# A change to a kernel

A Trainium2 kernel in raw Bass. Each change is traced through the code before it is run; then its result is given, and at the end why.

## The inputs

From the reference program:

~~~python
kernel_name = 'mk_decoder_postln_d2_seqx_r8_c8c1a5'
~~~

The reference program's inputs, by name, type and shape:

~~~text
x: float32 [8, 128, 128]
ctx_768: float32 [8, 120, 96]
L0_attn_W_qkv: float32 [768, 128]
L0_attn_W_proj: float32 [128, 256]
L0_attn_lambda_q1: float32 [8]
L0_attn_lambda_q2: float32 [8]
L0_attn_lambda_k1: float32 [8]
L0_attn_lambda_k2: float32 [8]
L0_xattn_Wq: float32 [128, 128]
L0_xattn_bq: float32 [128]
L0_xattn_Wk: float32 [96, 128]
L0_xattn_bk: float32 [128]
L0_xattn_Wv: float32 [96, 128]
L0_xattn_bv: float32 [128]
L0_ffn_router_w: float32 [128, 8]
L0_ffn_w1: float32 [8, 128, 512]
L0_ffn_w2: float32 [8, 512, 128]
L1_attn_Wqkv: float32 [16, 128, 24]
L1_attn_bqkv: float32 [16, 24]
L1_attn_Wout: float32 [128, 128]
L1_attn_bout: float32 [128]
L1_xattn_w_q: float32 [128, 1024]
L1_xattn_w_kv: float32 [96, 2048]
L1_xattn_w_out: float32 [1024, 128]
L1_xattn_b_out: float32 [128]
L1_ffn_router_w: float32 [128, 16]
L1_ffn_router_b: float32 [16]
L1_ffn_w1: float32 [16, 128, 256]
L1_ffn_b1: float32 [16, 256]
L1_ffn_w2: float32 [16, 256, 128]
L1_ffn_b2: float32 [16, 128]
~~~

## The kernel

This version passes the check below. Parts that the changes do not touch are left out, as marked.

~~~python
from contextlib import ExitStack
import numpy as np
import concourse.bass as bass
from concourse import mybir
F32 = mybir.dt.float32
BF16 = mybir.dt.bfloat16
F32R = mybir.dt.float32r
I32 = mybir.dt.int32
ALU = mybir.AluOpType
ACT = mybir.ActivationFunctionType
AX = mybir.AxisListType
P = 128
B = 8
T = B * P
HALF = T // 2
L = 120
CD = 96
NH = 16
HD = 8
XD = 64
PAIRS = NH // 2
# ... lines 22 to 25 left out
F1 = 256 // P
# ... lines 27 to 37 left out
BANK_M0, BANK_M1, BANK_S, BANK_T, BANK_O = 0, 1, 2, 4, 6
BANK_V, BANK_M = 6, 7
BANK_PART = (BANK_M0, BANK_M1, BANK_O, BANK_O + 1)
C_ID, C_TRI, C_COSQ, C_SINQ, C_COSK, C_SINK, C_CS, C_CT = (P * n for n in range(8))
# ... lines 42 to 78 left out
        self.order, self.at = order, {use: p for p, use in enumerate(order)}
# ... lines 80 to 97 left out
def decoder_kernel(nc, d, out):
    with ExitStack() as ctx:
# ... lines 100 to 107 left out
        xres = sb("xres", [P, B, P])
        racc = sb("racc", [P, B, P])
        xT = sb("xT", [P, T])
# ... lines 111 to 121 left out
        w1a = sb("w1a", [P, E0, F0 * P])
        w2a = sb("w2a", [P, E0, F0, P])
        before = w2a[:].rearrange("p e f n -> p (e f n)")
# ... lines 125 to 148 left out
        sm = sb("sm", [P, 12, 128])
# ... lines 150 to 172 left out
        otall = area(0, PAIRS, T)
# ... lines 174 to 178 left out
        def keys_E(n, half):
# ... lines 180 to 182 left out
            if n < AHEAD_KEYS:
                at = 2 * (n - 4) + half
# ... lines 185 to 199 left out
        ROW = 4 * HALF
        KEYS = PIECES * P * ROW
        stacks = nc.dram_tensor("stacks", [2 * KEYS], F32, kind="Internal")
        ident = con[:, C_ID:C_ID + P]
        fill = onesb[:].unsqueeze(1).to_broadcast([P, 4, P])
        def bank(n, k=1):
            return ps[:, n, :] if k == 1 else ps[:, n:n + k, :].rearrange("p a b -> p (a b)")
        def tiles(ap, n, w):
            return ap[:, 0:n * w].rearrange("p (a b) -> p a b", b=w)
        maxima_bank = bank(BANK_M)[:, 0:P]
        def pair_of(turns, kind, v, h):
            first = turns.first_bank(kind, v, h)
# ... lines 212 to 216 left out
        def half_of(ap, half):
            return ap[:, 4 * half:4 * half + 4, :]
        def early(n, k):
            return isinstance(n, int) and n < k
# ... lines 221 to 257 left out
        ln_var, ln_rstd, ln_out, ln_tp, ln_xT = (sem("ln_" + n) for n in ("var", "rstd", "out", "tp", "xT"))
# ... lines 259 to 266 left out
        f_xin, f_xinc, f_up, f_gelu, f_dn, f_ehi, f_erest, f_emid, f_epart, f_y, f_r = (
            sem("f_" + n) for n in ("xin", "xinc", "up", "gelu", "dn", "ehi", "erest", "emid", "epart", "y", "r"))
# ... lines 269 to 273 left out
        woE = oT[:, 0:4, :, :].rearrange("p a b c -> p (a b) c")
        g_w1, g_w2 = ([sem(f"g_{n}_{k}") for k in range(2)] for n in ("w1", "w2"))
        g_log, g_sub, g_exp, g_c, g_ct, g_ctc, g_b2, g_up, g_gelu, g_dn, g_acc, g_out = (
            sem("g_" + n) for n in ("log", "sub", "exp", "c", "ct", "ctc", "b2", "up", "gelu", "dn", "acc", "out"))
        block = ctx.enter_context(nc.Block())
        @block.sync
        def _(sp):
# ... lines 281 to 284 left out
            load(xT[:, HALF:T], d["xT"][:, HALF:T], ld_h)
# ... lines 286 to 293 left out
            load(xres[:], d["x"], ld_l)
# ... lines 295 to 302 left out
            def load_stacks(a, v, count):
                c, m, half = place(v, count)
                at = 4 * HD * m * ROW + (2 * c + half) * HALF
                slot, signal = v % RING, a.stack[v % RING]
                sp.dma_start(keys_of[slot].bitcast(F32), bass.AP(stacks, KEYS + 4 * HD * m * ROW + at, [[ROW, 8 * HD], [0, 2], [1, HALF]])
                             ).then_inc(signal, 16)
                for p in range(PIECES):
                    sp.dma_start(queries_of[slot][p:P:2, :].bitcast(F32), bass.AP(stacks, p * P * ROW + at, [[ROW, 4 * HD], [0, 2], [1, HALF]])
                                 ).then_inc(signal, 16)
            def heads(a, first, count, total):
                for v in range(first, first + count):
# ... lines 314 to 349 left out
            load(wkL, d["wkE"][:, AHEAD_KEYS * P:PAIRS * P], e_wv)
            for p, (queries, keys) in enumerate(((D.hi, D.hi), (D.qlo, D.klo))):
# ... lines 352 to 354 left out
                sp.dma_start(bass.AP(stacks, KEYS + p * ROW, [[2 * ROW, PAIRS * HD], [T, 2], [1, T]]), rope[:, 3 - p, :]
                             ).then_inc(D.kept, 16)
            sp.wait_ge(D.kept, 16 * 4)
            heads(D, 0, PAIRS, PAIRS)
# ... lines 359 to 363 left out
            sp.dma_start(woE, d["woE"]).then_inc(e_wo, 16)
            with sp.Fori(0, PAIRS // 2 - 1) as i:
                pair = [sp.snap(i * 2 + (u + 2)) for u in range(2)]
                projected = [sp.snap(i * 4 + 2 * (u + 1)) for u in range(2)]
                for u in range(2):
                    sp.wait_ge(e_q, projected[u])
                    weights(pair[u], u)
            def up_weights(e, slot):
                sp.dma_start(w1s[:, slot, :], d["w1b"][bass.ds(e, 1), :, :]).then_inc(g_w1[slot], 16)
                sp.dma_start(b1s[:, slot, :], d["b1"][bass.ds(e, 1), :, :]).then_inc(g_w1[slot], 16)
            def down_weights(e, slot):
                sp.dma_start(w2s[:, slot, :, :], d["w2b"][bass.ds(e, 1), :, :, :]).then_inc(g_w2[slot], 16)
            for e in range(2):
                up_weights(e, e)
                down_weights(e, e)
            with sp.Fori(0, E1 // 2 - 1) as i:
                nxt = [sp.snap(i * 2 + (u + 2)) for u in range(2)]
                done = [sp.snap(i * 8 + 4 * (u + 1)) for u in range(2)]
                used = [sp.snap(i * 4 + 2 * (u + 1)) for u in range(2)]
                for u in range(2):
                    sp.wait_ge(g_gelu, done[u])
                    up_weights(nxt[u], u)
                    sp.wait_ge(g_dn, used[u])
                    down_weights(nxt[u], u)
            for half in range(2):
                sp.wait_ge(ln_out, 2 * 5 + half + 1)
                sp.dma_start(out[:, 4 * half:4 * half + 4, :], xres[:, 4 * half:4 * half + 4, :]).then_inc(g_out, 16)
            sp.wait_ge(g_out, 32)
        @block.gpsimd
        def _(pool):
            for n, (tile, value) in enumerate((
                    (onesb[:], 1.0), (one[:], 1.0), (mhalf[:], -0.5), (vB[:, :, P:P + 1], 1.0), (vs[:], 0.0),
                    (vs[:, :, :, 16:17], 1.0))):
                nc.gpsimd.memset(tile, value).then_inc(fixed, 1)
                pool.wait_ge(fixed, n + 1)
            pch = Chain(pool, pchain)
            def sum_rotary(n, turn):
                pool.wait_ge(A.mul, turn)
                nc.gpsimd.tensor_tensor(rope[:, 2 * n, :], rope[:, 2 * n, :], rope[:, 2 * n + 1, :],
                                        ALU.subtract if n % 2 == 0 else ALU.add).then_inc(A.full, 1)
# ... lines 404 to 407 left out
            def values(a, v, count):
                c, m, half = place(v, count)
                wide = 16 if a is A else 8
                at = 64 * m + (0 if a is A else 8 * c)
                tiles_of = vall[:, 4 * half:4 * half + 4, 64 * m:64 * m + 64].rearrange("p b (j d) -> p j b d", j=4)
                if a is D:
# ... lines 414 to 419 left out
            def add_outputs(v):
# ... lines 421 to 426 left out
                nc.gpsimd.tensor_tensor(both, both, second.rearrange("p (j b) d -> p j b d", j=4), ALU.add).then_inc(A.norm, 1)
            def heads(a, count):
                pool.wait_ge(a.vall, 4 if a is A else 2)
                split_maxima(a, 0)
                split_maxima(a, 1)
                for n in range(count + 2):
# ... lines 433 to 438 left out
                    if a is A and n - 2 >= NH // 2:
# ... lines 440 to 446 left out
            def rsqrt(k, half):
                s = slice(4 * half, 4 * half + 4)
                pool.wait_ge(ln_var, 2 * k + half + 1)
                pch(nc.gpsimd.tensor_scalar(rstd[:, s], mv[:, s, 1], EPS, None, ALU.add))
                pch.wait()
                nc.gpsimd.tensor_tensor(rstd[:, s], rstd[:, s], mhalf[:, s], ALU.pow).then_inc(ln_rstd, 1)
            def add_bias(k, bias):
                pool.wait_ge(ln_xT, 2 * k)
                pool.wait_ge(ln_out, 2 * k)
                nc.gpsimd.tensor_tensor(xres[:], xres[:], over(bias[:], B), ALU.add).then_inc(resb, 1)
# ... lines 457 to 471 left out
            heads(D, PAIRS)
# ... lines 473 to 489 left out
        def _(pe):
            mm = nc.tensor.matmul
            def keep_busy(count, at):
                for _ in range(count):
                    mm(bank(at), onesb[:], fill, start=True, stop=True)
# ... lines 495 to 516 left out
            def scores_t(a, n, causal):
# ... lines 518 to 520 left out
                for b in range(4):
                    cols = slice(b * P, (b + 1) * P)
                    for j in range(4):
                        rows = slice(QUAD * j, QUAD * j + QUAD)
                        mm(banks[j][:, cols], k[rows, cols], q[rows, cols], start=not causal, stop=False)
                    for j in range(4):
                        rows = slice(QUAD * j, QUAD * j + QUAD)
                        last = mm(banks[j][:, cols], pick[rows, b, :], mT[rows, n % 2, :], start=False, stop=not causal or b == 3)
                        if b == 3 and j % 2 == 1:
                            last.then_inc(a.st, 1)
            def head_maxima(a, n):
# ... lines 532 to 536 left out
                nc.tensor.transpose(maxima_bank, mparts[:, n % 2].rearrange("p a b -> p (a b)"), ident).then_inc(a.mt, 1)
            def head_values(a, n, part):
# ... lines 539 to 543 left out
                for t in range(8 * part, 8 * part + 8):
                    j, k = divmod(t, 4)
                    last = mm(bank(BANK_V)[32 * k:32 * k + 32, j * P:(j + 1) * P], vs[:, n % 2, t, :], probs[:, n % 2, t, :],
# ... lines 547 to 549 left out
            def head_token(a, n, count):
                pe.wait_ge(a.ot, n + 1)
                pe.wait_ge(a.mc, min(n + 3, count))
                if a is A and n + 2 > FIRST_KEYS:
# ... lines 554 to 556 left out
                for k in range(4):
                    last = nc.tensor.transpose(bank(BANK_M)[:, k * P:(k + 1) * P], outT[:, k * P:(k + 1) * P], ident)
                last.then_inc(a.to, 1)
            def keys_ahead(n, pair, half):
# ... lines 561 to 564 left out
                mm(bank(BANK_M)[:, 0:480], wkA[:, pair * P:(pair + 1) * P], ctxT[:, half * 480:(half + 1) * 480],
                   start=True, stop=True).then_inc(ka_made, 1)
            def heads(a, count, causal):
                def loaded(n):
                    pe.wait_ge(a.stack[n % RING], (a.turns + n // RING + 1) * 16 * LOADS)
                for n in range(2):
                    loaded(n)
                    scores(a, n, causal)
                    keep_busy(LEAD[n], BANK_V)
                head_maxima(a, 0)
                keep_busy(LEAD[2], BANK_V)
                for n in range(count + 2):
                    if n < count:
                        scores_t(a, n, causal)
                    if n == 0:
                        keep_busy(LEAD[3], BANK_V)
# ... lines 581 to 589 left out
                    if n == 0:
                        keep_busy(LEAD[4], BANK_V)
                    if 0 <= n - 1 < count:
                        head_values(a, n - 1, 1)
                    if a is A and 0 <= n - FIRST_KEYS < 2 * AHEAD_KEYS:
                        keys_ahead(n, *divmod(n - FIRST_KEYS, 2))
            def finish(a, chunks, w):
                keep_busy(5, BANK_T)
                pe.wait_ge(a.norm, PAIRS)
                per = 4 // chunks
                banks = (BANK_S, BANK_S + 1, BANK_T, BANK_T + 1)
                for g in range(B // per):
                    for k in range(per):
                        for c in range(chunks):
                            o = bank(banks[g])[:, (k * chunks + c) * P:(k * chunks + c + 1) * P]
                            last = nc.tensor.transpose(o, oall[:, g * per + k, c * P:(c + 1) * P], ident)
                    last.then_inc(a.post, 1)
                for half in range(2):
                    pe.wait_ge(a.postc, (half + 1) * B // per // 2)
                    for k in range(4):
                        b = 4 * half + k
                        for c in range(chunks):
                            last = mm(bank(BANK_O + half)[:, k * P:(k + 1) * P], oT[:, b, c, :],
# ... lines 613 to 622 stand in the diff
                    to_feature_half(k, half)
            pe.wait_ge(fixed, 1)
            keep_busy(9, BANK_M0)
            pe.wait_ge(ld_a, 32)
            for t in range(4):
                for half in range(2):
                    if t == 0 and half == 1:
                        pe.wait_ge(ld_h, 16)
                    last = mm(bank(2 * t + half), wqk0[:, t, :], xT[:, half * HALF:(half + 1) * HALF],
                              start=True, stop=True)
                last.then_inc(A.qk, 1)
            pe.wait_ge(ld_b, 16)
            pe.wait_ge(A.mul, 2)
            for g in range(4):
                for k in range(2):
                    b = 2 * g + k
                    last = mm(bank(g)[:, k * 256:(k + 1) * 256], xT[:, b * P:(b + 1) * P], wv0[:], start=True, stop=True)
# ... lines 640 to 642 left out
            for half in range(2):
                mm(bank(4 + half)[:, 0:480], wkB[:], ctxT[:, half * 480:(half + 1) * 480],
                   start=True, stop=True).then_inc(bkv, 1)
            for half in range(2):
                for k in range(4):
                    b = 4 * half + k
                    last = mm(bank(6 + half)[0:L, k * P:(k + 1) * P], ctxT[:, b * L:(b + 1) * L], wvB[:],
# ... lines 650 to 652 left out
            keep_busy(4, BANK_M0)
# ... lines 654 to 658 left out
            keep_busy(10, BANK_T)
            to_feature(0)
            for half in range(2):
                pe.wait_ge(ln_xT, half + 1)
                mm(bank(BANK_S + half), wqB[:], xT[:, half * HALF:(half + 1) * HALF], start=True, stop=True).then_inc(b_q, 1)
            kb = before[:, 0:960]
            for half in range(2):
                pe.wait_ge(b_qc, half + 1)
                for k in range(4):
                    b = 4 * half + k
                    last = mm(bank(BANK_T + half)[:, k * L:(k + 1) * L], qB[:, b, :], kb[:, b * L:(b + 1) * L],
                              start=True, stop=True)
                last.then_inc(b_s, 1)
            for half in range(2):
                pe.wait_ge(b_exp, half + 1)
                for k in range(4):
                    last = nc.tensor.transpose(bank(BANK_S + half)[0:L, k * P:(k + 1) * P], probs[:, 0, 4 * half + k, 0:L],
                                               ident)
                last.then_inc(b_pt, 1)
            for g, (lo, hi) in enumerate(((0, 3), (3, 6), (6, 8))):
                o = bank((BANK_T, BANK_T + 1, BANK_O + 1)[g])
                pe.wait_ge(b_ptc, 1 if hi <= 4 else 2)
                for b in range(lo, hi):
                    last = mm(o[:, (b - lo) * 129:(b - lo + 1) * 129], probs[0:L, 1, b, :], vB[0:L, b, 0:129],
                              start=True, stop=True)
                last.then_inc(b_pv, 1)
            keep_busy(10, BANK_M1)
            to_feature(1)
            pe.wait_ge(ld_r, 16 * 2)
            for b in range(B):
                pe.wait_ge(ln_xT, 2 + b // 4 + 1)
                last = mm(bank(BANK_S)[:, b * E0:(b + 1) * E0], xT[:, b * P:(b + 1) * P], rw0[:], start=True, stop=True)
            last.then_inc(f_log, 1)
            keep_busy(4, BANK_M0)
            pe.wait_ge(f_one, 2)
            mm(bank(BANK_S + 1)[:, 0:B * E0], trib[:], smb[:, 0, :], start=True, stop=False)
            mm(bank(BANK_S + 1)[:, 0:B * E0], onesb[:], smb[:, 1, :], start=False, stop=True).then_inc(f_cnt, 1)
            pe.wait_ge(f_slot, 1)
            keep_busy(5, BANK_M0)
# ... lines 698 to 700 left out
            for b in range(B):
                pe.wait_ge(f_sel, b + 1)
                for half in range(2):
                    for p in range(PARTS):
                        last = mm(bank(BANK_O + half), xpart[:, p, b, :], sel[:, b, half * HALF:(half + 1) * HALF],
# ... lines 706 to 708 left out
            for b in range(B):
                last = mm(bank(BANK_T + b // 4)[:, b % 4 * P:(b % 4 + 1) * P],
                          sm[:, 9, b:b + 1].to_broadcast([P, P]), ident, start=True, stop=True)
# ... lines 712 to 743 left out
            def project_values(n, first):
                for half in range(2):
                    if 1 <= n < AHEAD_KEYS:
                        pe.wait_ge(e_vc, 2 * (n - 1) + half + 1)
                    for k in range(4):
                        b = 4 * half + k
                        last = mm(bank(first + half)[0:L, k * P:(k + 1) * P], ctxT[:, b * L:(b + 1) * L],
                                  wvA[:, n * P:(n + 1) * P], start=True, stop=True)
                    last.then_inc(e_v, 1)
            def project_late_keys(k):
                if k > 0:
                    pe.wait_ge(e_kc, 2 * k)
                for half in range(2):
                    mm(bank(BANK_T + half)[:, 0:480], wkL[:, k * P:(k + 1) * P], ctxT[:, half * 480:(half + 1) * 480],
                       start=True, stop=True).then_inc(e_k, 1)
            pe.wait_ge(f_r, 2)
            for t in range(2):
                for half in range(2):
                    pe.wait_ge(ln_xT, 4 + half + 1)
                    last = mm(bank(2 + 2 * t + half), wqkD[:, t, :], xT[:, half * HALF:(half + 1) * HALF],
                              start=True, stop=True)
                last.then_inc(D.qk, 1)
            for half in range(2):
                for k in range(4):
                    b = 4 * half + k
                    last = mm(bank(6 + half)[:, k * P:(k + 1) * P], xT[:, b * P:(b + 1) * P], wvD[:], start=True, stop=True)
                last.then_inc(D.vps, 1)
            pe.wait_ge(e_wv, 32)
            for n in range(AHEAD_KEYS):
                project_values(n, BANK_M0)
# ... lines 774 to 776 left out
            heads(D, PAIRS, causal=True)
            finish(D, 1, woD)
            def project_queries(n, slot):
                for half in range(2):
                    if n >= 2:
                        pe.wait_ge(e_oc, 2 * (n - 2) + half + 1)
                    mm(bank(BANK_O + half), wE[:, slot, :], xT[:, half * HALF:(half + 1) * HALF],
                       start=True, stop=True).then_inc(e_q, 1)
            def pair_scores(n, slot, half):
                first = (BANK_S, BANK_M0)[half]
                pe.wait_ge(e_qa, n * 2 + half + 1)
                if n >= 1:
                    pe.wait_ge(e_sub, (n - 1) * 4 + 2 * half + 2)
                for k in range(4):
                    b = 4 * half + k
                    for j in range(2):
                        rows = slice(XD * j, XD * j + XD)
                        last = mm(bank(first + j)[:, k * L:(k + 1) * L], qE[rows, slot, b, :],
# ... lines 795 to 797 left out
            def pair_weights(n, slot, g):
                pe.wait_ge(e_norm, n * 4 + g + 1)
                if n == 0:
                    pe.wait_ge(e_kc, 4)
                if not early(4 * n + g, 2):
                    pe.wait_ge(e_ptc, n * 4 + g - 1)
                for k in range(4):
                    last = nc.tensor.transpose(bank(BANK_T + g % 2)[0:L, k * P:(k + 1) * P],
                                               probs[:, slot, 4 * g + k, 0:L], ident)
                last.then_inc(e_pt, 1)
            def pair_values(n, slot):
                for half in range(2):
                    pe.wait_ge(e_ptc, n * 4 + 2 * half + 2)
                    if n >= 1:
                        pe.wait_ge(e_oc, n * 2 + half - 1)
                    for b in range(4 * half, 4 * half + 4):
                        for j in range(2):
                            last = mm(bank(BANK_O + half)[64 * j:64 * j + 64, b % 4 * P:(b % 4 + 1) * P],
                                      vE(n)[:, b, 64 * j:64 * j + 64], ptE[:, slot, 8 * half + 4 * j + b % 4, :], start=True, stop=True)
                    last.then_inc(e_pv, 1)
            def pair_step(n, slot, turn, last=False):
                if not last:
                    pe.wait_ge(e_w[1 - slot], (turn + slot) * 16)
                    project_queries(n + 1, 1 - slot)
                    if n == 0:
                        project_late_keys(1)
                    pair_scores(n + 1, 1 - slot, 0)
                    pair_scores(n + 1, 1 - slot, 1)
                for g in range(4):
                    pair_weights(n, slot, g)
                pair_values(n, slot)
            pe.wait_ge(D.y, 2)
            for n in range(AHEAD_KEYS, PAIRS):
                project_values(n, (BANK_S, BANK_T)[n - AHEAD_KEYS])
            keep_busy(3, BANK_M0)
            to_feature_half(3, 0)
            keep_busy(2, BANK_M0 + 1)
            to_feature_half(3, 1)
            pe.wait_ge(ln_xT, 8)
            pe.wait_ge(e_vc, 2 * PAIRS)
            pe.wait_ge(e_w[0], 16)
            project_queries(0, 0)
# ... lines 840 to 861 stand in the diff
            def up(e, slot, turn):
                for half in range(2):
                    up_half(e, slot, turn, half)
            def down(e, slot, turn, first=False):
# ... lines 866 to 872 stand in the diff
                        b = 4 * half + k
                        for f in range(F1):
# ... lines 875 to 890 stand in the diff
                    b = 4 * half + k
                    last = nc.tensor.transpose(bank(BANK_O + half)[0:E1, k * P:(k + 1) * P], sm[:, 11, b * E1:(b + 1) * E1],
                                               ident)
                last.then_inc(g_ct, 1)
            up(2, 0, 2)
            pe.wait_ge(g_ctc, 2)
            for half in range(2):
                for k in range(4):
                    b = 4 * half + k
                    last = mm(bank(BANK_O + half)[:, k * P:(k + 1) * P], oT[0:E1, b, 0, :], b2s[:], start=True, stop=True)
                last.then_inc(g_b2, 1)
            pe.wait_ge(g_acc, 2)
            down(1, 1, 1, first=True)
            with pe.Fori(1, E1 // 2 - 1) as i:
                for u in range(2):
                    up(i * 2 + u + 1, 1 - u, i + 1 + u)
                    down(i * 2 + u, u, i + 1)
            up(E1 - 1, 1, E1 // 2)
# ... lines 909 to 911 left out
        def _(act):
            ach = Chain(act, achain)
            def fn(o, i, f, **kw):
                return nc.scalar.activation(o, i, f, **kw)
            def heads(a, count):
                def exponentials(n, h):
# ... lines 918 to 920 left out
                    fn(probs[:, n % 2, 8 * h:8 * h + 8, :], pair_of(a.use, "t", n, h), ACT.Exp).then_inc(a.exp, 1)
                def copy_maxima(n):
                    act.wait_ge(a.mt, n + 1)
                    fn(mT[:, n % 2, :], maxima_bank, ACT.Copy).then_inc(a.mc, 1)
                def copy_outputs(n):
# ... lines 926 to 928 left out
                    fn(outT[:], bank(BANK_V), ACT.Copy).then_inc(a.ot, 1)
                copy_maxima(0)
                for n in range(count + 1):
# ... lines 932 to 937 left out
                        copy_outputs(n - 1)
                    if a is A and 0 <= n - FIRST_KEYS < 2 * AHEAD_KEYS:
                        i = n - FIRST_KEYS
                        if i == 0:
                            act.wait_ge(A.kept, 16 * 8)
                        act.wait_ge(ka_made, i + 1)
                        fn(keys_E(i // 2, i % 2), bank(BANK_M)[:, 0:480], ACT.Copy
                           ).then_inc(ka_copied, 1)
            def finish(a, chunks):
                per = 4 // chunks
                banks = (BANK_S, BANK_S + 1, BANK_T, BANK_T + 1)
                for g in range(B // per):
# ... lines 950 to 958 stand in the diff
            def table_of(f):
                ach(fn(lams[:, 7:8], one[:], f))
                ach.wait()
            act.wait_ge(ld_c, 16)
            for dst, c in ((identb, C_ID), (trib, C_TRI), (causS, C_CS), (causT, C_CT)):
                fn(dst[:], con[:, c:c + P], ACT.Copy).then_inc(tables, 1)
            def values(g):
                act.wait_ge(A.vps, g + 1)
                fn(vall[:, 2 * g:2 * g + 2, :], bank(g).rearrange("p (a b) -> p a b", a=2), ACT.Copy).then_inc(A.vall, 1)
            for g in range(4):
                values(g)
            act.wait_ge(lam_sum, 1)
            fn(lams[:, 2:4], lams[:, 0:2], ACT.Exp).then_inc(lam_exp, 1)
            act.wait_ge(ld_l, 16 * 7)
            fn(pick[:], pick_in, ACT.Copy).then_inc(tables, 1)
            for half in range(2):
                act.wait_ge(bkv, half + 1)
                fn(kTB[:, half, :], bank(4 + half)[:, 0:480], ACT.Identity, bias=bkB[:, 0:1]).then_inc(bkvc, 1)
            act.wait_ge(fixed, 4)
            for half in range(2):
                act.wait_ge(bkv, 2 + half + 1)
                fn(vB[0:L, 4 * half:4 * half + 4, 0:P], tiles(bank(6 + half)[0:L, :], 4, P), ACT.Copy).then_inc(bkvc, 1)
            heads(A, NH)
            finish(A, 2)
            feature_copies(0)
            for half in range(2):
                act.wait_ge(b_sub, half + 1)
                tile = probs[:, 0, 4 * half:4 * half + 4, 0:L]
                fn(tile, tile, ACT.Exp).then_inc(b_exp, 1)
            for half in range(2):
                act.wait_ge(b_pt, half + 1)
                fn(probs[0:L, 1, 4 * half:4 * half + 4, :], tiles(bank(BANK_S + half)[0:L, :], 4, P), ACT.Copy).then_inc(b_ptc, 1)
            for half in range(2):
                act.wait_ge(ln_out, 2 + half + 1)
                fn(half_of(xpart[:, 0], half), half_of(xres, half), ACT.Copy).then_inc(f_hi, 1)
                feature_copy(1, half)
            for half in range(2):
                act.wait_ge(f_rest, half + 1)
                fn(half_of(xpart[:, 1], half), half_of(racc, half), ACT.Copy).then_inc(f_mid, 1)
            act.wait_ge(f_sub, 1)
            fn(sm[:, 1, 0:64], sm[:, 0, 0:64], ACT.Exp).then_inc(f_exp, 1)
            table_of(ACT.Gelu_apprx_tanh)
            act.wait_ge(f_xin, 1)
            for half in range(2):
                fn(xin[:, half * HALF:(half + 1) * HALF], bank(BANK_O + half), ACT.Copy).then_inc(f_xinc, 1)
            for half in range(2):
                act.wait_ge(f_srow, half + 1)
                fn(slotrow[:, half * HALF:(half + 1) * HALF], bank(BANK_T + half), ACT.Copy).then_inc(f_srowc, 1)
            def hi_part(q):
                act.wait_ge(f_dn, 2 * q + 2)
                fn(epart[:, 0, 2 * q:2 * q + 2, :], tiles(bank(BANK_PART[q]), 2, P), ACT.Copy).then_inc(f_ehi, 1)
            def mid_part(q):
                act.wait_ge(f_erest, q + 1)
                fn(epart[:, 1, 2 * q:2 * q + 2, :], eout[:, 2 * q:2 * q + 2, :], ACT.Copy).then_inc(f_emid, 1)
            for e in range(E0):
# ... lines 1014 to 1016 left out
                fn(hid0[:, e % 2, :], bank(BANK_S + e % 2), ACT.Gelu_apprx_tanh).then_inc(f_gelu, 1)
# ... lines 1018 to 1024 left out
            table_of(ACT.Exp)
            feature_copies(2)
            def copy_values(n, first):
                for half in range(2):
                    act.wait_ge(e_v, n * 2 + half + 1)
                    fn(vE(n)[:, 4 * half:4 * half + 4, :], tiles(bank(first + half)[0:L, :], 4, P),
                       ACT.Copy).then_inc(e_vc, 1)
            for n in range(AHEAD_KEYS):
                copy_values(n, BANK_M0)
            heads(D, PAIRS)
            finish(D, 1)
            def copy_queries(n, slot):
                for half in range(2):
# ... lines 1038 to 1040 left out
                    fn(qE[:, slot, 4 * half:4 * half + 4, :], tiles(bank(BANK_O + half), 4, P),
                       ACT.Copy, scale=XD ** -0.5).then_inc(e_qa, 1)
            def copy_late_keys(k):
                for half in range(2):
                    act.wait_ge(e_k, 2 * k + half + 1)
                    fn(keys_E(AHEAD_KEYS + k, half), bank(BANK_T + half)[:, 0:480], ACT.Copy).then_inc(e_kc, 1)
            def pair_exps(n, slot, g):
                act.wait_ge(e_sub, n * 4 + g + 1)
                tile = probs[:, slot, 4 * g:4 * g + 4, 0:L]
                fn(tile, tile, ACT.Exp).then_inc(e_exp, 1)
            def pair_weights(n, slot, g):
                act.wait_ge(e_pt, n * 4 + g + 1)
                if g == 0 and not early(n, 2):
                    act.wait_ge(e_pv, 2 * (n - 1))
                fn(ptE[:, slot, 4 * g:4 * g + 4, :], tiles(bank(BANK_T + g % 2)[0:L, :], 4, P), ACT.Copy).then_inc(e_ptc, 1)
            def pair_outputs(n, half):
                act.wait_ge(e_pv, n * 2 + half + 1)
                fn(otall[:, n, half * HALF:(half + 1) * HALF], bank(BANK_O + half), ACT.Copy).then_inc(e_oc, 1)
            def pair_step(n, slot):
                copy_queries(n + 1, 1 - slot)
                if n == 0:
                    copy_late_keys(1)
                pair_weights(n, slot, 0)
                pair_weights(n, slot, 1)
                pair_exps(n + 1, 1 - slot, 0)
                pair_weights(n, slot, 2)
                pair_exps(n + 1, 1 - slot, 1)
                pair_weights(n, slot, 3)
                pair_exps(n + 1, 1 - slot, 2)
                pair_outputs(n, 0)
                pair_exps(n + 1, 1 - slot, 3)
                pair_outputs(n, 1)
            for n in range(AHEAD_KEYS, PAIRS):
                copy_values(n, (BANK_S, BANK_T)[n - AHEAD_KEYS])
            feature_copies(3)
            copy_queries(0, 0)
            pair_exps(0, 0, 0)
            copy_late_keys(0)
            for g in range(1, 4):
                pair_exps(0, 0, g)
            for n in range(PAIRS - 1):
                pair_step(n, n % 2)
            for g in range(4):
                pair_weights(PAIRS - 1, 1, g)
# ... lines 1085 to 1106 stand in the diff
            with act.Fori(1, E1 // 2) as i:
                for u in range(2):
                    act.wait_ge(g_w1[u], (i + 1) * 32)
                    gelus(i * 2 + u, u)
        @block.vector
        def _(dve):
            dch = Chain(dve, dchain)
            tt, ts, stt = nc.vector.tensor_tensor, nc.vector.tensor_scalar, nc.vector.scalar_tensor_tensor
            def link(ins):
                dch(ins)
                dch.wait()
            def heads(a, count, finish_head):
# ... lines 1119 to 1137 left out
            def finish_a(v, slot):
                c, m, half = place(v, NH)
                dve.wait_ge(A.to, v + 1)
                o = tiles(bank(BANK_M), 16, 32)
                link(nc.vector.reciprocal(rz[:], o[:, :, 16]))
                if c == 0:
                    tt(oall[:, 4 * half:4 * half + 4, 64 * m:64 * m + 64].rearrange("p b (j d) -> p j b d", j=4),
                       o[:, :, 0:16].rearrange("p (j b) d -> p j b d", j=4),
                       along(rz[:], 16).rearrange("p (j b) d -> p j b d", j=4), ALU.mult).then_inc(A.div, 1)
                else:
                    if m > 0:
                        dve.wait_ge(A.norm, 2 * (m - 1) + half + 1)
                    tt(ot[:, half], o[:, :, 0:16], along(rz[:], 16), ALU.mult).then_inc(A.div, 1)
            def finish_d(v, slot):
                c, m, half = place(v, PAIRS)
                dve.wait_ge(D.to, v + 1)
                o = tiles(bank(BANK_M), 16, 32)
                link(nc.vector.reciprocal(rz[:], o[:, :, 8]))
                to = oall[:, 4 * half:4 * half + 4, 64 * m:64 * m + 64].rearrange("p b (j d) -> p j b d", j=4)
                tt(to[:, :, :, 8 * c:8 * c + 8], o[:, :, 0:8].rearrange("p (j b) d -> p j b d", j=4),
# ... lines 1158 to 1161 left out
            def low_keys(a, n, turn):
                dve.wait_ge(a.hi, turn)
                tt(rope[:, 2 * n, :], rope[:, 2 * n, :], rope[:, 2 * n + 1, :], ALU.subtract).then_inc(a.klo, 1)
            def ln_stats(k, half):
                s = range(4 * half, 4 * half + 4)
                for b in s:
                    dch(nc.vector.bn_stats(bst[:, b, :], racc[:, b, :]))
# ... lines 1169 to 1174 left out
            def ln_apply(k, half):
                s = range(4 * half, 4 * half + 4)
                dve.wait_ge(ln_rstd, 2 * k + half + 1)
                for b in s:
                    last = ts(xres[:, b, :], racc[:, b, :], mv[:, b, 0:1], rstd[:, b:b + 1], ALU.subtract, ALU.mult)
                    if b < s[-1]:
                        dch(last)
                last.then_inc(ln_out, 1)
            dve.wait_ge(ld_c, 16)
            def rotary(n, t0, cos, sin):
                mine, other = (t0, t0 + 2) if n % 2 == 0 else (t0 + 2, t0)
                for k, (at, table) in enumerate(((mine, cos), (other, sin))):
                    last = tt(rope[:, 2 * n + k, :].rearrange("p (a b) -> p a b", b=P),
                              bank(at, 2).rearrange("p (a b) -> p a b", b=P), over(con[:, table:table + P], B), ALU.mult)
# ... lines 1189 to 1209 left out
            nc.vector.tensor_reduce(lams[:, 0:2], lamin[:, 0:2, :], AX.X, ALU.add).then_inc(lam_sum, 1)
# ... lines 1211 to 1222 left out
            for half in range(2):
                dve.wait_ge(b_q, half + 1)
                ts(qB[:, 4 * half:4 * half + 4, :], tiles(bank(BANK_S + half), 4, P), bqB[:, 0:1], float(P) ** -0.5,
                   ALU.add, ALU.mult).then_inc(b_qc, 1)
# ... lines 1227 to 1248 left out
            for half in range(2):
                dve.wait_ge(f_hi, half + 1)
                tt(half_of(racc, half), half_of(xres, half), half_of(xpart[:, 0], half), ALU.subtract).then_inc(f_rest, 1)
# ... lines 1252 to 1261 left out
            link(nc.vector.tensor_reduce(sm[:, 5, 0:B], logits, AX.X, ALU.max))
            tt(by_token(0), logits, along(sm[:, 5, 0:B], E0), ALU.subtract).then_inc(f_sub, 1)
            link(tt(by_token(2), logits, along(sm[:, 5, 0:B], E0), ALU.is_equal))
            link(nc.vector.tensor_tensor_scan(sm[:, 3, 0:64], con[:, C_R8:C_R8 + 64], sm[:, 2, 0:64], 0.0, ALU.mult, ALU.add))
            link(stt(by_expert(sm[:, 4, 0:64]), by_token(3), 1.0, by_token(2), ALU.is_equal, ALU.mult))
            link(nc.vector.tensor_tensor_scan(sm[:, 7, 0:64], con[:, C_R8:C_R8 + 64], sm[:, 4, 0:64], 0.0, ALU.mult, ALU.add))
            nc.vector.tensor_copy(smb[:, 0, :], sm[:, 4, 0:64]).then_inc(f_one, 1)
            tt(smb[:, 1, :], sm[:, 7, 0:64], sm[:, 4, 0:64], ALU.subtract).then_inc(f_one, 1)
            dve.wait_ge(f_exp, 1)
            link(nc.vector.tensor_reduce(sm[:, 6, 0:B], by_token(1), AX.X, ALU.add))
            link(nc.vector.reciprocal(sm[:, 6, 0:B], sm[:, 6, 0:B]))
            dve.wait_ge(f_cnt, 1)
            count = bank(BANK_S + 1)[:, 0:64]
            link(tt(sm[:, 7, 0:64], count, sm[:, 4, 0:64], ALU.mult))
            link(nc.vector.tensor_reduce(sm[:, 8, 0:B], by_expert(sm[:, 7, 0:64]), AX.X, ALU.add))
            link(ts(sm[:, 10, 0:B], sm[:, 8, 0:B], float(P), None, ALU.is_le))
            link(tt(sm[:, 7, 0:64], sm[:, 4, 0:64], con[:, C_EOFF:C_EOFF + 64], ALU.mult))
            link(nc.vector.tensor_reduce(sm[:, 9, 0:B], by_expert(sm[:, 7, 0:64]), AX.X, ALU.add))
            link(tt(sm[:, 9, 0:B], sm[:, 9, 0:B], sm[:, 8, 0:B], ALU.add))
            link(tt(sm[:, 9, 0:B], sm[:, 9, 0:B], sm[:, 10, 0:B], ALU.mult))
            ts(sm[:, 9, 0:B], sm[:, 9, 0:B], -1.0, None, ALU.add).then_inc(f_slot, 1)
            dve.wait_ge(f_slot, 1)
            for b in range(B):
                ts(sel[:, b, :], con[:, C_IOTA:C_IOTA + T], sm[:, 9, b:b + 1], None, ALU.is_equal).then_inc(f_sel, 1)
# ... lines 1286 to 1288 left out
            for q in range(E0 // 2):
                two = slice(2 * q, 2 * q + 2)
                dve.wait_ge(f_ehi, q + 1)
                tt(eout[:, two, :], tiles(bank(BANK_PART[q]), 2, P), epart[:, 0, two, :], ALU.subtract).then_inc(f_erest, 1)
                dve.wait_ge(f_emid, q + 1)
                tt(epart[:, 2, two, :], eout[:, two, :], epart[:, 1, two, :], ALU.subtract).then_inc(f_epart, 1)
            for half in range(2):
                dve.wait_ge(f_y, half + 1)
                for k in range(4):
                    b = 4 * half + k
                    last = stt(racc[:, b, :], bank(BANK_T + half)[:, k * P:(k + 1) * P], sm[:, 6, b:b + 1], xres[:, b, :],
                               ALU.mult, ALU.add)
# ... lines 1301 to 1305 left out
            ln_apply(2, 0)
            ln_apply(2, 1)
            dve.wait_ge(ld_d, 16 * 11)
            for n in range(2):
                dve.wait_ge(D.qk, n + 1)
                ts(rope[:, 2 * n, :], bank(2 + 2 * n, 2), bqkD[:, n:n + 1], HD ** -0.5 if n == 0 else 1.0,
                   ALU.add, ALU.mult).then_inc(D.full, 1)
# ... lines 1313 to 1315 left out
            for half in range(2):
                dve.wait_ge(D.vps, half + 1)
                tt(vall[:, 4 * half:4 * half + 4, 0:P], tiles(bank(6 + half), 4, P), over(bvD[:], 4), ALU.add).then_inc(D.vall, 1)
            heads(D, PAIRS, finish_d)
            dve.wait_ge(resb, 2)
            for half in range(2):
                dve.wait_ge(D.y, half + 1)
                link(tt(half_of(racc, half), tiles(bank(BANK_O + half), 4, P), half_of(xres, half), ALU.add))
                ln_stats(3, half)
            ln_apply(3, 0)
            ln_apply(3, 1)
            def pair_maxima(n, slot):
                if not early(n, 2):
                    dve.wait_ge(e_pt, 4 * (n - 1))
                for g in range(4):
                    dve.wait_ge(e_s, n * 4 + g + 1)
                    s = tiles(bank((BANK_S, BANK_S + 1, BANK_M0, BANK_M0 + 1)[g]), 4, L)
                    nc.vector.tensor_reduce(negm[:, slot, 4 * g:4 * g + 4], s, AX.X, ALU.max).then_inc(e_max, 1)
                    dve.wait_ge(e_max, n * 4 + g + 1)
                    tt(probs[:, slot, 4 * g:4 * g + 4, 0:L], s, along(negm[:, slot, 4 * g:4 * g + 4], L),
                       ALU.subtract).then_inc(e_sub, 1)
            def pair_sums(n, slot):
                if not early(n, 2):
                    dve.wait_ge(e_norm, 4 * (n - 1))
                for g in range(4):
                    r = rzE[:, slot, 4 * g:4 * g + 4]
                    dve.wait_ge(e_exp, n * 4 + g + 1)
                    link(nc.vector.tensor_reduce(r, probs[:, slot, 4 * g:4 * g + 4, 0:L], AX.X, ALU.add))
                    nc.vector.reciprocal(r, r).then_inc(e_rz, 1)
            pair_maxima(0, 0)
            pair_sums(0, 0)
            pair_maxima(1, 1)
            pair_sums(1, 1)
            with dve.Fori(1, PAIRS // 2) as i:
                dch.enter(i, 1, 2 * 4)
                for u in range(2):
                    pair_maxima(i * 2 + u, u)
                    pair_sums(i * 2 + u, u)
# ... lines 1354 to 1364 stand in the diff
            link(tt(b16(5), tiles(bank(BANK_O), B, E1), over(rb1[:], B), ALU.add))
            top = sm[:, 9, 0:B * 8].rearrange("p (b k) -> p b k", k=8)
            for b in range(B):
                dch(nc.vector.max(top[:, b, :], b16(5)[:, b, :]))
            dch.wait()
            tt(b16(0), b16(5), top[:, :, 0:1].to_broadcast([P, B, E1]), ALU.subtract).then_inc(g_sub, 1)
            fourth = top[:, :, TOPK - 1:TOPK].to_broadcast([P, B, E1])
            dch(tt(b16(2), b16(5), fourth, ALU.is_gt))
            link(tt(b16(3), b16(5), fourth, ALU.is_equal))
            dch(nc.vector.tensor_reduce(sm[:, 6, 0:B], b16(2), AX.X, ALU.add))
            link(nc.vector.tensor_tensor_scan(sm[:, 4, :], con[:, C_R16:C_R16 + B * E1], sm[:, 3, :], 0.0, ALU.mult, ALU.add))
            link(ts(sm[:, 6, 0:B], sm[:, 6, 0:B], -1.0, float(TOPK), ALU.mult, ALU.add))
            link(tt(b16(4), b16(4), along(sm[:, 6, 0:B], E1), ALU.is_le))
            link(tt(b16(3), b16(3), b16(4), ALU.mult))
            link(tt(b16(7), b16(2), b16(3), ALU.add))
            dve.wait_ge(g_exp, 1)
            link(tt(b16(7), b16(7), b16(1), ALU.mult))
            link(nc.vector.tensor_reduce(sm[:, 8, 0:B], b16(7), AX.X, ALU.add))
            link(nc.vector.reciprocal(sm[:, 8, 0:B], sm[:, 8, 0:B]))
            tt(b16(11), b16(7), along(sm[:, 8, 0:B], E1), ALU.mult).then_inc(g_c, 1)
            for half in range(2):
                dve.wait_ge(g_b2, half + 1)
                tt(half_of(racc, half), tiles(bank(BANK_O + half), 4, P), half_of(xres, half), ALU.add).then_inc(g_acc, 1)
            def accumulate(e, slot, half):
                banks = (BANK_M0, BANK_O)[slot]
                dve.wait_ge(g_dn, e * 2 + half + 1)
                dve.wait_ge(g_acc, e * 2 + half + 1)
                for k in range(4):
                    b = 4 * half + k
                    last = stt(racc[:, b, :], bank(banks + half)[:, k * P:(k + 1) * P],
                               sm[:, 11, bass.ds(b * E1 + e, 1)], racc[:, b, :], ALU.mult, ALU.add)
# ... lines 1396 to 1414 left out
            ln_apply(5, 0)
            ln_apply(5, 1)
def kernel(**inputs):
# ... lines 1418 to 1423 left out
    def pair_order(w):
        n = w.shape[1]
        return w.reshape(PAIRS, 2, n, HD).transpose(2, 0, 3, 1).reshape(n, P)
    wkv = a["L1_xattn_w_kv"]
    arrays = {
        "con": constant_table(),
        "xT": a["x"].reshape(T, P).T,
# ... lines 1431 to 1448 left out
        "woE": a["L1_xattn_w_out"].reshape(PAIRS, P, P).transpose(1, 0, 2), "boE": a["L1_xattn_b_out"].reshape(1, P),
        "rw1": a["L1_ffn_router_w"], "rb1": a["L1_ffn_router_b"].reshape(1, E1), "b2s": a["L1_ffn_b2"],
        "w1b": a["L1_ffn_w1"], "b1": a["L1_ffn_b1"].reshape(E1, F1, P).transpose(0, 2, 1),
        "w2b": a["L1_ffn_w2"].reshape(E1, F1, P, P).transpose(0, 2, 1, 3),
# ... lines 1453 to 1463 left out
~~~

## The check

Each version is built for the chip and then run in the instruction-level simulator with its race detector on. The run must end, and the outputs must be finite and agree with the reference within bounds. A version can fail by a data race, a semaphore race, a deadlock, NaN or inf, wrong values, a read of memory that it has not written, or a refusal by the build. The simulator fills memory that was never written with NaN and refuses most reads of bytes that still belong to an earlier tile. The race detector takes semaphore waits and drains, with what follows from them, as order. Queue order serves between TensorE's matmuls and transposes, except in the row-tile case below; on another engine it does not order a compute instruction's write after an earlier compute instruction's read, whatever the distance. It also counts as data races, when nothing orders them, two engines on one PSUM bank and 32-partition quadrant, reads included; two matmuls from different row tiles of one tiling mode into one bank and quadrant; and two Pool instructions in which different Q7 cores both read or both write the same 16 partitions, the cores being counted from each operand's start partition. A wait on an engine's compute instruction covers its earlier compute instructions. Most reads of SBUF or PSUM bytes last written under another tensor's name are refused, padding included.

## Change 1, to the kernel above

~~~diff
--- before.py
+++ after.py
@@ -613,10 +613,10 @@
                                       w[:, c, :] if chunks == 2 else w[:],
                                       start=c == 0, stop=c == chunks - 1)
                     last.then_inc(a.y, 1)
-            def to_feature_half(k, half):
+            def to_feature_half(k, half, first=BANK_M0):
                 pe.wait_ge(ln_out, 2 * k + half + 1)
                 for j in range(4):
-                    last = nc.tensor.transpose(bank(BANK_M0 + half)[:, j * P:(j + 1) * P], xres[:, 4 * half + j, :], ident)
+                    last = nc.tensor.transpose(bank(first + half)[:, j * P:(j + 1) * P], xres[:, 4 * half + j, :], ident)
                 last.then_inc(ln_tp, 1)
             def to_feature(k):
                 for half in range(2):
@@ -840,22 +840,41 @@
             for half in range(2):
                 pair_scores(0, 0, half)
             project_late_keys(0)
-            for n in range(PAIRS):
-                pair_step(n, n % 2, n // 2 + 1, last=n == PAIRS - 1)
+            def project_out(at, half, blocks, pairs):
+                for k in blocks:
+                    b = 4 * half + k
+                    for p in pairs:
+                        last = mm(bank(at)[:, k * P:(k + 1) * P], otall[:, p, b * P:(b + 1) * P], woE[:, p, :],
+                                  start=p == pairs[0], stop=p == pairs[-1])
+                return last
+            OLDER, NEWER = range(0, PAIRS - 2), range(PAIRS - 2, PAIRS)
+            for n in range(PAIRS - 1):
+                pair_step(n, n % 2, n // 2 + 1)
+            pe.wait_ge(e_wo, 16)
+            pe.wait_ge(e_oc, 2 * (PAIRS - 2))
+            pe.wait_ge(e_sub, 4 * PAIRS - 1)
+            project_out(BANK_M0, 0, (0, 1), OLDER)
+            pair_weights(PAIRS - 1, 1, 0)
+            pair_weights(PAIRS - 1, 1, 1)
+            project_out(BANK_M0, 0, (2,), OLDER)
+            pair_weights(PAIRS - 1, 1, 2)
+            pair_weights(PAIRS - 1, 1, 3)
+            project_out(BANK_M0, 0, (3,), OLDER).then_inc(e_y, 1)
+            pair_values(PAIRS - 1, 1)
+            pe.wait_ge(e_sub, 4 * PAIRS)
+            pe.wait_ge(e_oc, 2 * PAIRS - 1)
+            project_out(BANK_S, 0, range(4), NEWER).then_inc(e_y, 1)
             pe.wait_ge(e_oc, 2 * PAIRS)
-            pe.wait_ge(e_wo, 16)
-            for half in range(2):
-                for k in range(4):
-                    b = 4 * half + k
-                    for p in range(PAIRS):
-                        last = mm(bank(BANK_O + half)[:, k * P:(k + 1) * P], otall[:, p, b * P:(b + 1) * P], woE[:, p, :],
-                                  start=p == 0, stop=p == PAIRS - 1)
-                last.then_inc(e_y, 1)
+            project_out(BANK_M1, 1, (0, 1, 2), range(PAIRS))
+            to_feature_half(4, 0, BANK_O)
+            project_out(BANK_M1, 1, (3,), range(PAIRS)).then_inc(e_y, 1)
             def up_half(e, slot, turn, half):
                 pe.wait_ge(g_w1[slot], turn * 32)
                 for f in range(F1):
                     u = F1 * half + f
-                    if not early(e, 1):
+                    if early(e, 2) and e == 1:
+                        pe.wait_ge(g_gelu, F1 * 2 * half + f + 1)
+                    elif not early(e, 1):
                         pe.wait_ge(g_gelu, e * 4 + u - 3)
                     mm(bank(BANK_S + u), w1s[:, slot, f * P:(f + 1) * P], xT[:, half * HALF:(half + 1) * HALF],
                        start=True, stop=True).then_inc(g_up, 1)
@@ -866,7 +885,7 @@
                 banks = (BANK_M0, BANK_O)[slot]
                 pe.wait_ge(g_w2[slot], turn * 16)
                 for half in range(2):
-                    pe.wait_ge(g_gelu, e * 4 + 2 * half + 2)
+                    pe.wait_ge(g_gelu, e * 4 + 2 * half + 2 if not early(e, 1) or half == 0 else 6)
                     if not first:
                         pe.wait_ge(g_acc, e * 2 + half - 1)
                     for k in range(4):
@@ -875,16 +894,18 @@
                             last = mm(bank(banks + half)[:, k * P:(k + 1) * P], hid1[:, slot, f, b * P:(b + 1) * P],
                                       w2s[:, slot, f, :], start=f == 0, stop=f == F1 - 1)
                     last.then_inc(g_dn, 1)
-            keep_busy(10, BANK_T)
-            for half in range(2):
-                to_feature_half(4, half)
-                pe.wait_ge(ln_xT, 8 + half + 1)
-                up_half(0, 0, 1, half)
+            pe.wait_ge(ln_xT, 8 + 1)
+            up_half(0, 0, 1, 0)
+            up_half(1, 1, 1, 0)
+            keep_busy(4, BANK_T)
+            to_feature_half(4, 1, BANK_O)
+            pe.wait_ge(ln_xT, 8 + 2)
+            up_half(0, 0, 1, 1)
             for b in range(B):
                 last = mm(bank(BANK_O)[:, b * E1:(b + 1) * E1], xT[:, b * P:(b + 1) * P], rw1[:], start=True, stop=True)
             last.then_inc(g_log, 1)
             down(0, 0, 1, first=True)
-            up(1, 1, 1)
+            up_half(1, 1, 1, 1)
             pe.wait_ge(g_c, 1)
             for half in range(2):
                 for k in range(4):
@@ -950,9 +971,9 @@
                     act.wait_ge(a.post, g + 1)
                     o = oT[:, g * per:(g + 1) * per, 0:chunks, :]
                     fn(o, bank(banks[g]).rearrange("p (a b c) -> p a b c", b=chunks, c=P), ACT.Copy).then_inc(a.postc, 1)
-            def feature_copy(k, half):
+            def feature_copy(k, half, first=BANK_M0):
                 act.wait_ge(ln_tp, 2 * k + half + 1)
-                fn(xT[:, half * HALF:(half + 1) * HALF], bank(BANK_M0 + half), ACT.Copy).then_inc(ln_xT, 1)
+                fn(xT[:, half * HALF:(half + 1) * HALF], bank(first + half), ACT.Copy).then_inc(ln_xT, 1)
             def feature_copies(k):
                 for half in range(2):
                     feature_copy(k, half)
@@ -1085,22 +1106,24 @@
             for half in range(2):
                 pair_outputs(PAIRS - 1, half)
             table_of(ACT.Gelu)
-            feature_copies(4)
-            def gelus(e, slot, first=False):
-                for half in range(2):
+            def gelus(e, slot, halves=(0, 1), made=None):
+                for half in halves:
                     for f in range(F1):
                         u = F1 * half + f
-                        act.wait_ge(g_up, e * 4 + u + 1)
-                        if u == 0 and not first:
+                        act.wait_ge(g_up, e * 4 + u + 1 if made is None else made + f + 1)
+                        if u == 0 and made is None:
                             act.wait_ge(g_dn, e * 2 - 2)
                         fn(hid1[:, slot, f, half * HALF:(half + 1) * HALF], bank(BANK_S + u), ACT.Gelu,
                            bias=b1s[:, slot, f:f + 1]).then_inc(g_gelu, 1)
+            feature_copy(4, 0, BANK_O)
             for e in range(2):
                 act.wait_ge(g_w1[e], 32)
-                gelus(e, e, first=True)
-                if e == 0:
-                    act.wait_ge(g_sub, 1)
-                    fn(sm[:, 1, :], sm[:, 0, :], ACT.Exp).then_inc(g_exp, 1)
+                gelus(e, e, (0,), 2 * e)
+            feature_copy(4, 1, BANK_O)
+            gelus(0, 0, (1,), 4)
+            act.wait_ge(g_sub, 1)
+            fn(sm[:, 1, :], sm[:, 0, :], ACT.Exp).then_inc(g_exp, 1)
+            gelus(1, 1, (1,), 6)
             for half in range(2):
                 act.wait_ge(g_ct, half + 1)
                 fn(oT[0:E1, 4 * half:4 * half + 4, 0, :], tiles(bank(BANK_O + half)[0:E1, :], 4, P), ACT.Copy).then_inc(g_ctc, 1)
@@ -1354,11 +1377,16 @@
                 dch.leave(PAIRS // 2 - 1)
             dve.wait_ge(resb, 3)
             for half in range(2):
-                dve.wait_ge(e_y, half + 1)
-                link(tt(half_of(racc, half), tiles(bank(BANK_O + half), 4, P), half_of(xres, half), ALU.add))
+                if half == 0:
+                    dve.wait_ge(e_y, 1)
+                    link(tt(half_of(racc, 0), tiles(bank(BANK_M0), 4, P), half_of(xres, 0), ALU.add))
+                    dve.wait_ge(e_y, 2)
+                    link(tt(half_of(racc, 0), tiles(bank(BANK_S), 4, P), half_of(racc, 0), ALU.add))
+                else:
+                    dve.wait_ge(e_y, 3)
+                    link(tt(half_of(racc, 1), tiles(bank(BANK_M1), 4, P), half_of(xres, 1), ALU.add))
                 ln_stats(4, half)
-            ln_apply(4, 0)
-            ln_apply(4, 1)
+                ln_apply(4, half)
             def b16(n):
                 return sm[:, n, :].rearrange("p (b e) -> p b e", e=E1)
             dve.wait_ge(g_log, 1)
~~~

### Trace

1. Hunks in order.
- PE `to_feature_half` gains `first` (default BANK_M0).
- The PE last pair step is unrolled. `project_out` writes M0 (bank 0), S (2) and M1 (1) in place of O and O+1. `e_y` now counts to 3, and `to_feature_half(4, 0, BANK_O)` is interleaved.
- `up_half` has a new wait for e=1. `down` has a new `g_gelu` count for e=0.
- The PE order becomes up(0) half 0, up(1) half 0, the transposes, up(0) half 1, logits, down(0), up(1) half 1.
- ACT `feature_copy` gains `first`, and `gelus` gains `halves` and `made`, in the matching order.
- DVE reads M0, then S, then M1, with `ln_apply(4, half)` inside the loop.
- The SP block is untouched.

2. Are banks M0, S and M1 free for `project_out`? For n=7, `pair_maxima` brings `e_sub` to 29, 30, 31, 32 after reading S, S+1, M0, M1. PE waits for 31 (`4 * PAIRS - 1`) before M0, and for 32 before S and M1. Each bank's DVE reader is covered by those waits.

3. Is otall ready? `e_oc` rises by two per pair. The wait `2 * (PAIRS - 2)` = 12 covers pairs 0 to 5, which is OLDER. The wait for 15 covers pair 6 and half 0 of pair 7, and the half 0 product reads blocks 0 to 3 only. The wait for 16 covers the rest. `e_wo` is waited for before the first woE read. Every operand has its producer.

4. Is the split sum complete? M0 holds pairs 0 to 5, started at p=0 and stopped at p=5. S holds pairs 6 and 7. DVE adds M0 to xres into racc, links, then adds S to racc. Each block finishes before the next start flag clears the bank's bits. The PSUM page of the Trainium skill says such a clear touches bits and not data, so the finished blocks survive.

5. Can PE wait for ever at `to_feature_half(4, 0, BANK_O)`, with block 3 of M1 still to come? It waits for `ln_out` 9. DVE needs only `e_y` 2 for half 0, and both increments are earlier in PE order. `rsqrt(4, 0)` on Pool needs `ln_var` 9, which DVE gives before `ln_apply(4, 0)`. The Pool call lines are left out. In the printed bodies, half 0 does not need half 1, so no cycle shows.

6. Do the transposes collide in O and O+1? PE waited for `e_oc` 16, so ACT has finished reading banks 6 and 7. The logits write bank 6 after `ln_xT` 9 and 10, that is, after ACT's copy of bank 6. `keep_busy(4, BANK_T)` follows `pair_values`, which waited for `e_ptc` 32. No open reader remains.

7. Reuse of M0, M1 and S: `up_half(0, 0, 1, 0)` writes S after `ln_out` 9, past DVE's read of S. `down(0)` writes M0 and M1 after `ln_out` 10, past the M1 read. These are ordered.

8. GELU count, by hand. PE gives `g_up` 1,2 (e0 h0), 3,4 (e1 h0), 5,6 (e0 h1), 7,8 (e1 h1). ACT waits with `made` = 0, 2, 4, 6, which matches, and gives `g_gelu` in the same order.
- `up_half(1,1,1,0)` waits for 1 and 2 on banks 2 and 3, the e0 h0 readers.
- `up_half(1,1,1,1)` waits for 5 and 6 on banks 4 and 5, the e0 h1 readers.
- `down(0)` waits for 2, then 6. `down(1)` waits for 6, then 8.
- `up(2,0,2)` waits for 5, 6, 7, 8, at or past the last readers 3, 4, 7, 8.

On PE and ACT the new numbering is consistent.

9. Who else waits on `g_gelu`? SP does: `done = [sp.snap(i * 8 + 4 * (u + 1)) for u in range(2)]`, then `sp.wait_ge(g_gelu, done[u])` and `up_weights(nxt[u], u)`. At i=0, u=0 the threshold is 4 and nxt is 2. The DMAs write `w1s[:, 0, :]` and `b1s[:, 0, :]` with expert 2. In the old order, 4 meant all four activations of expert 0. Now 4 means e0 h0 and e1 h0 only. What still reads slot 0 of expert 0 at that point?
- PE `up_half(0, 0, 1, 1)` reads `w1s[:, 0, ...]` for `g_up` 5 and 6.
- ACT `gelus(0, 0, (1,), 4)` reads `b1s[:, 0, f:f + 1]` for `g_gelu` 5 and 6.

10. Does some other line hold that DMA back? Before it in SP order stand the first loads of both experts and the pair loop's weight loads. Neither needs `ln_out` 10 or `g_up` 6. The wait for `g_dn` comes after `up_weights` in the loop body. On PE, `pe.wait_ge(g_w1[slot], 32)` was already met and puts nothing before the refill. The refill and the reads of e0 h1 are therefore unordered. PE is in fact likely to be later, because it must pass `keep_busy`, `ln_out` 10, four transposes and ACT's copy first.

11. Slot 1: the wait for 8 at u=0+1 covers every activation of expert 1. At i=1 the thresholds are 12 and 16, with the sequential order restored. `down_weights` at `g_dn` 2 and 4 is still right. Only the first trip of slot 0 is exposed.

12. DVE neighbours: `ln_apply(4, 0)` writes xres half 0 and reads mv and rstd of half 0. The following half 1 work touches other slices, and its chain links come later. The middle lines of `ln_stats` are left out. Nothing printed conflicts.

13. Weighing: banks, counts and sums on PE, ACT and DVE line up. The fault is the unchanged SP threshold of 4, which now releases the refill of `w1s` and `b1s` slot 0 before expert 0's second half has read them. No wait orders them on any schedule, so the race detector should report a data race. Wrong values would be the consequence, met later.

Verdict before the run: it fails with a data race (chance of passing: 4 in 100).

### Result

The version failed with a data race.

~~~text
RaceCondition: Single-core race (core 0)
READ(w1a) without proper synchronization with prior op WRITE(w1a) that updates g_w1_0 to 48, but this READ only waited on g_w1_0 >= 32. The prior op is SDMA packets on HWDGE queue of SP (qSPDynamicHW) engines 0,1,2,3,4,5,6,7,8,9,10,11,12,13,14,15 (#135 on engine 0).
Prior Instruction I-257 :  SP DMACopy out=[dt.float32@w1a_set+2048:[[4096, 128], [1, 256]], R64[SP_bcreg0_lo:SP_bcreg0_hi]] in=[dt.float32@in_w1b_set:R[SP_tmp_255][[256, 128], [1, 256]], R64[SP_bcreg0_lo:SP_bcreg0_hi]] queue=qSPDynamicHW mode=Copy oob_is_err=True cce_op=AluOpType.bypass single_packet=False ant_dge_precooked=True  update:S[g_w1_0]+=16
Current Instruction I-4089 :  PE Matmult wait:S[g_w1_0]>=32 out=[dt.float32@ps_set+2048:[[4096, 128], [1, 512]]] in=[dt.float32@xT_set+512:[[1024, 128], [1, 512]], dt.float32@w1a_set+2048:[[4096, 128], [1, 128]]] start_tensor_calc=True stop_tensor_calc=True tile_size=(128, 128) tile_position=(0, 0)  update:S[g_up]++1
~~~

## Trying a fix

Step 9 found this: I-257 is its `w1s` slot 0 refill, taking `g_w1_0` to 48; I-4089, waiting only for 32, is `up_half(0, 0, 1, 1)` into bank 4. The first refill needs `g_gelu` 6; one SP wait before the loop leaves later thresholds unchanged.

~~~diff
--- before.py
+++ after.py
@@ -377,4 +377,5 @@
                 up_weights(e, e)
                 down_weights(e, e)
+            sp.wait_ge(g_gelu, 6)
             with sp.Fori(0, E1 // 2 - 1) as i:
                 nxt = [sp.snap(i * 2 + (u + 2)) for u in range(2)]
~~~

Count 6 follows both second-half activations of expert 0, so the PE reads of `w1s` and ACT reads of `b1s` in slot 0 precede the refill. Those activations need only the initial loads, already issued, so no cycle shows. Slot 1 still waits for 8, later trips for 12 and up. The remaining risk is a second fault hidden by the first, perhaps in left-out lines; the printed bank and count orders hold. Chance of passing: 91 in 100.

The patched version passed the check.

The run confirms that SP's wait for `g_gelu` 6 orders the refill of slot 0; the patched version was not run on a chip. This cures the fault, on the `b1s` side too, and gives up only a refill start before 6. "Those activations need only the initial loads" is too narrow: they also need `pe.wait_ge(ln_xT, 8 + 2)`, hence DVE and Pool work.

## Why change 1 failed

The rule is the one that the check states: semaphore waits and drains, with what follows from them, are order. A weight slot may be refilled only when such order puts the refill after its last reader. Before the change, expert 0's activations came first on ACT, so the old first threshold covered every reader of slot 0.

On a chip the harm could be real: the Trainium skill's big-picture page calls unsynchronised concurrent access to one memory a real hazard. Expert 0's second half could use expert 2's weights.

The trace in hindsight. The trace's verdict was right. Step 9 decided it, by asking who else waits on `g_gelu`, and step 10 closed the way out, since the wait on `g_w1` was already met. Step 5 rests partly on the Pool call lines and step 12 on the middle of `ln_stats`, both left out. The pass of the patched version settles for the check the doubts about bank reuse, the split sum and a possible cycle in steps 2 to 8, since the patch adds only one SP wait.

To carry over. When a change reorders the instructions that increment a counting semaphore, recompute what each threshold means for every waiter, including waiters on engines that the change leaves untouched, such as the engine that issues the DMAs refilling a weight slot.
